# A change to a kernel

A Trainium2 kernel in raw Bass. Each change is traced through the code before it is run; then its result is given, and at the end why.

## The inputs

The reference program's inputs, by name, type and shape:

~~~text
L0_attn_x: float32 [16, 256, 128]
L0_attn_A: float32 [128, 16, 16]
L0_attn_Bp: float32 [128, 16]
L0_attn_Cp: float32 [128, 16]
L0_attn_Dp: float32 [128]
L0_attn_Wg: float32 [128, 128]
L0_attn_bg: float32 [128]
L0_attn_gamma: float32 [128]
L0_attn_beta: float32 [128]
L0_ffn_router_w: float32 [128, 8]
L0_ffn_w1: float32 [8, 128, 512]
L0_ffn_b1: float32 [8, 512]
L0_ffn_w2: float32 [8, 512, 128]
L0_ffn_b2: float32 [8, 128]
L0_ffn_gamma: float32 [8, 128]
L0_ffn_beta: float32 [8, 128]
L1_attn_Wq: float32 [128, 128]
L1_attn_Wk: float32 [128, 128]
L1_attn_Wv: float32 [128, 128]
L1_attn_Wo: float32 [128, 128]
L1_attn_bo: float32 [128]
L1_ffn_U1: float32 [128, 32]
L1_ffn_V1: float32 [32, 512]
L1_ffn_b1: float32 [512]
L1_ffn_U2: float32 [512, 32]
L1_ffn_V2: float32 [32, 128]
L1_ffn_b2: float32 [128]
~~~

## The kernel

This version passes the check below. Parts that the changes do not touch are left out, as marked.

~~~python
from contextlib import ExitStack
import concourse.bass as bass
from concourse import mybir
F32 = mybir.dt.float32
I32 = mybir.dt.int32
ALU = mybir.AluOpType
ACT = mybir.ActivationFunctionType
AXX = mybir.AxisListType.X
P = 128
D = 128
BATCH, SEQ = 16, 256
TILES = BATCH * SEQ // P
GT = 4
GROUPS = TILES // GT
GW = GT * P
N = 16
CH8 = P // N
BLK = D // CH8
E = 8
F = 512
FC = F // P
CHD = D // GROUPS
HPAD = SEQ + P
H, DH = 16, 8
R4 = 4
RANK = 32
TOPK = 2
MQ = 2
MW = MQ * P
MTILES = (TILES * P * TOPK + E * (MW - 1)) // MW
MTILES += MTILES % 2
SLOTS = MTILES * MW
LEAD = 2
ONE = 1
NEWTON = 3
NORM = 2 + 3 + 3 * NEWTON
class Count:
    def __init__(self, eng, sem):
        self.eng, self.sem, self.base, self.n = eng, sem, 0, 0
    def mark(self, ins):
        self.n += 1
        ins.then_inc(self.sem, 1)
    def wait(self):
        self.eng.wait_ge(self.sem, self.base + self.n)
    def enter(self, i, per):
        self.start, self.per = self.base + self.n, per
        self.base, self.n = i * per + self.start, 0
    def leave(self, trips):
        assert self.n == self.per, (self.n, self.per)
        self.base, self.n = self.start + trips * self.per, 0
def two_layer_kernel(nc, x, A, At, BpT, CpT, DpR, WgRw, bg, gamma, beta, w1, b1T, w2, b2, egamma, ebeta,
                     Wq, Wk, Wv, Wo, bo, U1R, V1, fb1T, U2, V2R, fb2, out):
    with ExitStack() as ctx:
        def sb(name, shape):
            return ctx.enter_context(nc.sbuf_tensor(name, shape, F32))
        def sem(name):
            return ctx.enter_context(nc.semaphore(name))
# ... lines 58 to 61 left out
        w1_sb = sb("w1_sb", [P, E, F])
        w2_sb = sb("w2_sb", [P, E, FC, D])
        b1_sb = sb("b1_sb", [P, E, FC])
        eb2 = sb("eb2", [P, E, D])
        egam = sb("egam", [P, E, D])
        ebet = sb("ebet", [P, E, D])
# ... lines 68 to 71 left out
        ident = sb("ident", [P, P])
# ... lines 73 to 75 left out
        M = big[:, 0:BLK * P].rearrange("p (g c) -> p g c", g=BLK)
# ... lines 77 to 86 left out
        h_sb = sb("h_sb", [P, BLK, N])
        zero_sb = sb("zero_sb", [P, P])
        mid = sb("mid", [P, 4096])
        Rbd = mid[:, 0:BLK * P].rearrange("p (g d j) -> p g d j", g=BLK, d=CH8)
        hT = mid[:, 0:2048].rearrange("p (s c t) -> p s c t", s=2, c=FC)
        w1s = mid[:, 2048:3072].rearrange("p (s f) -> p s f", s=2)
        res = mid[:, 3072:3584].rearrange("p (s q d) -> p s q d", s=2, q=MQ)
        eo = mid[:, 3584:4096].rearrange("p (s q d) -> p s q d", s=2, q=MQ)
        b1s = sb("b1s", [P, 2, FC])
        xt = sb("xt", [P, 2, MQ, D])
        xb = sb("xb", [P, 2, MQ, D])
        xT = sb("xT", [P, 2, MW])
        stats = sb("stats", [P, TILES, 6])
        mv = sb("mv", [P, TILES, 2])
        rstd = sb("rstd", [P, TILES])
        ve = sb("ve", [P, TILES])
        sq = sb("sq", [P, TILES])
        mv4 = sb("mv4", [P, GT, 2])
        rstd4 = sb("rstd4", [P, GT])
# ... lines 106 to 116 left out
        eid = ctx.enter_context(nc.sbuf_tensor("eid", [P, MTILES], I32))
        pos = ctx.enter_context(nc.sbuf_tensor("pos", [P, TOPK, TILES], I32))
# ... lines 119 to 153 left out
        S = sb("S", [P, 2, P])
        bank = [ctx.enter_context(nc.psum_tensor(f"bank{i}", [P, 512], F32)) for i in range(8)]
        y1_all = w1_sb[:, :, :].rearrange("p e f -> p (e f)").rearrange("p (t d) -> p t d", d=D)
        y2_all = w2_sb[:, :, :, :].rearrange("p e c d -> p (e c) d")
        slots_in = nc.dram_tensor("slots_in", [SLOTS, D], F32, kind="Internal")
        slots_out = nc.dram_tensor("slots_out", [SLOTS, D], F32, kind="Internal")
        h_dram = nc.dram_tensor("impulse_responses", [D, HPAD], F32, kind="Internal")
# ... lines 161 to 164 left out
        s_w_in = sem("w_in")
# ... lines 166 to 188 left out
        s_counted = sem("counted")
        s_pos_ready = sem("pos_ready")
        s_gap_ready = sem("gap_ready")
        s_gap_exp = sem("gap_exp")
        s_slots_zeroed = sem("slots_zeroed")
        s_scattered = sem("scattered")
        s_xt_in0 = sem("xt_in0")
        s_xt_in1 = sem("xt_in1")
        s_xT_tr = sem("xT_tr")
        s_xT_ready = sem("xT_ready")
        s_w1s_ready = sem("w1s_ready")
        s_xb_ready = sem("xb_ready")
        s_hid_done = sem("hid_done")
        s_hid_ready = sem("hid_ready")
        s_o_done = sem("o_done")
        s_res_ready = sem("res_ready")
        s_e_ready = sem("e_ready")
        s_e_scaled = sem("e_scaled")
        s_st_ready = sem("st_ready")
        s_st_out0 = sem("st_out0")
        s_st_out1 = sem("st_out1")
        s_ssm_done = sem("ssm_done")
        s_y_ready = sem("y_ready")
        s_gathered = sem("gathered")
        s_pool_chain = sem("pool_chain")
        s_dve_chain = sem("dve_chain")
        s_xb1_ready = sem("xb1_ready")
# ... lines 216 to 243 left out
        s_out_done = sem("out_done")
        s_v_ready = sem("v_ready")
        s_tok_done = sem("tok_done")
        s_bias_ready = sem("bias_ready")
        s_small_masks = sem("small_masks")
        s_dve_pace = sem("dve_pace")
        s_pool_pace = sem("pool_pace")
        s_bc_in = sem("bc_in")
        s_first_columns = sem("first_columns")
        s_group_in = [sem(f"group_in{g}") for g in range(GROUPS)]
        s_toep_in = (s_toep_in0, s_toep_in1)
        s_xt_in = (s_xt_in0, s_xt_in1)
        s_st_out = (s_st_out0, s_st_out1)
        block = ctx.enter_context(nc.Block())
        x_t = x.rearrange("(t p) d -> p t d", p=P)
        out_t = out.rearrange("(t p) d -> p t d", p=P)
        @block.sync
        def _(sp):
            sp.dma_start(wg_sb[:, :], WgRw).then_inc(s_wg_in, 16)
# ... lines 263 to 273 left out
            for src, dst in ((gamma, gam_bc), (beta, bet_bc), (bo, bo_bc), (fb2, fb2_bc)):
                sp.dma_start(dst[:, :], src.rearrange("(a d) -> a d", a=1).broadcast_to([P, D])).then_inc(s_const_in, 16)
            sp.dma_start(slots_in.ap().rearrange("(q p) d -> p q d", p=P),
                         zero_sb[:, :].rearrange("p (a d) -> p a d", a=1).broadcast_to([P, SLOTS // P, D])).then_inc(s_slots_zeroed, 16)
            sp.dma_start(b1_sb[:, :, :], b1T).then_inc(s_w_in, 16)
            for src, dst in ((b2, eb2), (egamma, egam), (ebeta, ebet)):
                sp.dma_start(dst[:, :, :], src.rearrange("(a e) d -> a e d", a=1).broadcast_to([P, E, D])).then_inc(s_w_in, 16)
            for k in range(4):
                sp.dma_start(w1_sb[:, 2 * k:2 * k + 2, :], w1.rearrange("e d f -> d e f")[:, 2 * k:2 * k + 2, :]).then_inc(s_w_in, 16)
                sp.dma_start(w2_sb[:, 2 * k:2 * k + 2, :, :],
                             w2.rearrange("e (c f) d -> f e c d", c=FC)[:, 2 * k:2 * k + 2]).then_inc(s_w_in, 16)
            sp.wait_ge(s_h_ready, 1)
            for i in range(CH8):
# ... lines 287 to 295 left out
                if g >= 2:
                    sp.wait_ge(s_ssm_done, g - 1)
                sp.dma_start(toep[g % 2], bass.AP(tensor=h_dram, offset=g * (CHD * HPAD) + 1,
                                                  ap=[[1, P], [HPAD, CHD], [1, SEQ]])).then_inc(s_toep_in[g % 2], 16)
            slots_r = slots_in.ap().rearrange("(j q p) d -> p j q d", q=MQ, p=P)
            slots_w = slots_out.ap().rearrange("(j q p) d -> p j q d", q=MQ, p=P)
            def load(j, p):
                sp.dma_start(xt[:, p, :, :], slots_r[:, bass.ds(j, 1), :, :].rearrange("p a q d -> p (a q) d")).then_inc(s_xt_in[p], 16)
            def store(j, p):
                sp.wait_ge(s_st_ready, j + 1)
                sp.dma_start(slots_w[:, bass.ds(j, 1), :, :].rearrange("p a q d -> p (a q) d"), eo[:, p, :, :]).then_inc(s_st_out[p], 16)
            sp.wait_ge(s_scattered, 16 * TOPK * TILES)
            load(0, 0)
            load(1, 1)
            with sp.Fori(0, MTILES // 2 - 1) as i:
                for p in range(2):
                    sp.wait_ge(s_xT_tr, 2 * i + p + 1)
                    sp.wait_ge(s_xb_ready, 2 * i + p + 1)
                    load(2 * i + p + 2, p)
                    store(2 * i + p, p)
            for p in range(2):
                store(MTILES - 2 + p, p)
            with sp.Fori(0, GROUPS) as g:
                sp.wait_ge(s_out_ready, g + 1 + ONE)
                sp.dma_start(out_t[:, bass.ds(GT * g, GT), :], yo.rearrange("p (q d) -> p q d", q=GT)).then_inc(s_out_done, 16)
            sp.wait_ge(s_out_done, 16 * GROUPS + ONE)
        @block.gpsimd
        def _(pool):
            chain = Count(pool, s_pool_chain)
            for started in (s_sig_ready, s_rev_ready, s_y_ready, s_out_ready, s_am_ready, s_tr_done, s_xn_saved, s_av_done,
                            s_out_done, s_st_out0, s_st_out1):
                pool.sem_inc(started, ONE)
            for started in (s_res_ready, s_o_done):
                pool.sem_inc(started, LEAD)
            pool.memset(zero_sb[:, :], 0.0)
            pool.memset(big[:, :], 0.0).then_inc(s_zeroed, 1)
            pool.memset(ones[:, :], 1.0)
            pool.memset(bg_sb[:, D:], 0.0)
            for t in (ident, flip, causal, same_head, head_sum, mask8, ones_sq):
                last = pool.memset(t[:, :], 1.0)
            chain.mark(last)
            chain.wait()
            def keep(t, view, pattern, base, mult, op):
                pool.affine_select(out=view, in_=view, pattern=pattern, compare_op=op, fill=0.0, base=base,
                                   channel_multiplier=mult)
# ... lines 341 to 365 left out
            with pool.Fori(0, GROUPS) as g:
                pool.wait_ge(s_xn_ready, GT * g + GT)
                pool.sem_inc(s_pool_pace, 1)
                pool.tensor_copy(xn_all[:, bass.ds(GT * g, GT), :], xn[:, :, :]).then_inc(s_xn_saved, 1)
            pool.wait_ge(s_slots_zeroed, 16)
            pool.wait_ge(s_pos_ready, 1)
            pool.wait_ge(s_xn_saved, GROUPS + ONE)
            for t in range(TILES):
                for k in range(TOPK):
                    pool.indirect_dma_start(out=slots_in.ap(), out_offset=bass.IndirectOffsetOnAxis(ap=pos[:, k, t:t + 1], axis=0),
                                            in_=xn_all[:, t, :], in_offset=None).then_inc(s_scattered, 16)
            def prepare(j, k, p):
                e = pool.value_load(eid[0:1, bass.ds(j, 1)], min_val=0, max_val=E - 1)
                pool.wait_ge(s_hid_done, 2 * (j - 1))
                pool.wait_ge(s_hid_ready, j - 1)
                pool.sem_inc(s_pool_pace, 1)
                pool.tensor_copy(w1s[:, p, :], w1_sb[:, bass.ds(e, 1), :].rearrange("p a f -> p (a f)"))
                pool.tensor_copy(b1s[:, p, :], b1_sb[:, bass.ds(e, 1), :].rearrange("p a f -> p (a f)")).then_inc(s_w1s_ready, 1)
                pool.wait_ge(s_xt_in[p], 16 * k + 16)
                pool.wait_ge(s_res_ready, j - 1 + LEAD)
                pool.sem_inc(s_pool_pace, 1)
                pool.tensor_tensor(xb[:, p, :, :], xt[:, p, :, :], eb2[:, bass.ds(e, 1), :].broadcast_to([P, MQ, D]), ALU.add)\
                    .then_inc(s_xb_ready, 1)
            def scale(j, p):
                e = pool.value_load(eid[0:1, bass.ds(j, 1)], min_val=0, max_val=E - 1)
                pool.wait_ge(s_e_ready, j + 1)
                pool.sem_inc(s_pool_pace, 1)
                pool.tensor_tensor(eo[:, p, :, :], eo[:, p, :, :], egam[:, bass.ds(e, 1), :].broadcast_to([P, MQ, D]), ALU.mult)\
                    .then_inc(s_e_scaled, 1)
                pool.wait_ge(s_e_scaled, j + 1)
                pool.sem_inc(s_pool_pace, 1)
                pool.tensor_tensor(eo[:, p, :, :], eo[:, p, :, :], ebet[:, bass.ds(e, 1), :].broadcast_to([P, MQ, D]), ALU.add)\
                    .then_inc(s_st_ready, 1)
            pool.wait_ge(s_w_in, 16 * 12)
            for j in range(2):
                e = pool.value_load(eid[0:1, j:j + 1], min_val=0, max_val=E - 1)
                pool.tensor_copy(w1s[:, j, :], w1_sb[:, bass.ds(e, 1), :].rearrange("p a f -> p (a f)"))
                pool.tensor_copy(b1s[:, j, :], b1_sb[:, bass.ds(e, 1), :].rearrange("p a f -> p (a f)")).then_inc(s_w1s_ready, 1)
                pool.wait_ge(s_xt_in[j], 16)
                pool.tensor_tensor(xb[:, j, :, :], xt[:, j, :, :], eb2[:, bass.ds(e, 1), :].broadcast_to([P, MQ, D]), ALU.add)\
                    .then_inc(s_xb_ready, 1)
            with pool.Fori(0, MTILES // 2 - 1) as i:
                for p in range(2):
                    prepare(2 * i + p + 2, i + 1, p)
                    scale(2 * i + p, p)
            for p in range(2):
                scale(MTILES - 2 + p, p)
            for k in range(2):
                pool.wait_ge(s_st_out[k], 16 * (MTILES // 2) + ONE)
            pool.wait_ge(s_o_done, MTILES + LEAD)
            for g in range(GROUPS):
                for t in range(GT * g, GT * g + GT):
                    for k, dst in enumerate((y1_all, y2_all)):
                        pool.indirect_dma_start(out=dst[:, t, :], out_offset=None, in_=slots_out.ap(),
                                                in_offset=bass.IndirectOffsetOnAxis(ap=pos[:, k, t:t + 1], axis=0)).then_inc(s_group_in[g], 16)
# ... lines 421 to 426 left out
        def _(pe):
            mm = nc.tensor.matmul
            pe.wait_ge(s_a_in, 16 * (2 * CH8 + 1))
            pe.wait_ge(s_first_columns, 2)
            def level(lv):
                k = 2 ** (lv % 4)
                vec, mat = (AiC, Mt) if lv < 4 else (AjB, M)
# ... lines 434 to 458 left out
            with pe.Fori(0, GROUPS) as g:
# ... lines 460 to 463 left out
                pe.wait_ge(s_xnT_ready, g + 1)
                pe.wait_ge(s_sig_ready, 2 * g + ONE)
                for q in range(GT):
                    gp = bank[1 + q // 2][:, (D + E) * (q % 2):(D + E) * (q % 2 + 1)]
                    mm(gp, xnT[:, P * q:P * q + P], wg_sb[:, :], start=True, stop=False)
                    last = mm(gp, ones[:, :], bg_sb[:, :], start=False, stop=True)
                    if q % 2:
                        last.then_inc(s_gate_done, 1)
            pe.wait_ge(s_sig_ready, 2 * GROUPS + ONE)
            level(4)
            level(5)
# ... lines 475 to 487 left out
            with pe.Fori(0, GROUPS // 2) as h:
                for j in range(2):
                    pe.wait_ge(s_xg_ready, 2 * h + j + 1)
                    pe.wait_ge(s_rev_ready, 2 * h + ONE)
                    mm(bank[2 + j][:, :], flip[:, :], xg_all[:, bass.ds(GT * 2 * h + GT * j, GT), :].rearrange("p q d -> p (q d)"),
                       start=True, stop=True).then_inc(s_rev_done, 1)
            pe.wait_ge(s_rev_ready, GROUPS + ONE)
            with pe.Fori(0, GROUPS // 2) as h:
                for b in range(2):
                    yp = bank[4 + b][:, :].rearrange("p (t d) -> p t d", d=CHD)
                    pe.wait_ge(s_toep_in[b], 16 * h + 16)
                    pe.wait_ge(s_y_ready, 2 * h + ONE)
                    for d in range(CHD):
                        ch = bass.ds(2 * CHD * h + (CHD * b + d), 1)
                        mm(yp[:, :, d], toep[b][:, d, 0:P], xg_all[:, :, ch].rearrange("p t a -> p (t a)"),
                           start=True, stop=False, skip_group_check=True)
                        last = mm(yp[:, 1::2, d], toep[b][:, d, P:SEQ], xg_all[:, 0::2, ch].rearrange("p t a -> p (t a)"),
                                  start=False, stop=True, skip_group_check=True)
                    last.then_inc(s_ssm_done, 1)
            def turn(j, k, p):
                pe.wait_ge(s_xt_in[p], 16 * k + 16)
                for q in range(MQ):
                    last = nc.tensor.transpose(bank[6 + p][:, P * q:P * q + P], xt[:, p, q, :], ident[:, :])
                last.then_inc(s_xT_tr, 1)
            def first(j, p):
                pe.wait_ge(s_xT_ready, j + 1)
                pe.wait_ge(s_w1s_ready, j + 1)
                for c in range(FC):
                    last = mm(bank[2 * p + c // 2][:, MW * (c % 2):MW * (c % 2) + MW], w1s[:, p, P * c:P * c + P], xT[:, p, :],
                              start=True, stop=True)
                    if c % 2:
                        last.then_inc(s_hid_done, 1)
            def second(j, p):
                e = pe.value_load(eid[0:1, bass.ds(j, 1)], min_val=0, max_val=E - 1)
                pe.wait_ge(s_hid_ready, j + 1)
                pe.wait_ge(s_res_ready, j - 1 + LEAD)
                for q in range(MQ):
                    for c in range(FC):
                        last = mm(bank[4 + p][:, P * q:P * q + P], hT[:, p, c, P * q:P * q + P],
                                  w2_sb[:, bass.ds(e, 1), c, :].rearrange("p a d -> p (a d)"), start=(c == 0), stop=(c == FC - 1))
                last.then_inc(s_o_done, 1)
            pe.wait_ge(s_w_in, 16 * 12)
            pe.wait_ge(s_y_ready, GROUPS + ONE)
            pe.wait_ge(s_h_ready, 1)
            pe.wait_ge(s_pos_ready, 1)
            turn(0, 0, 0)
            turn(1, 0, 1)
            first(0, 0)
            with pe.Fori(0, MTILES // 2 - 1) as i:
                for p in range(2):
                    pe.wait_ge(s_xT_ready, 2 * i + p + 1)
                    turn(2 * i + p + 2, i + 1, p)
                    first(2 * i + p + 1, 1 - p)
                    second(2 * i + p, p)
            first(MTILES - 1, 1)
            second(MTILES - 2, 0)
            second(MTILES - 1, 1)
            pe.wait_ge(s_l1_in, 160)
            pe.wait_ge(s_small_masks, 1)
            pe.wait_ge(s_res_ready, MTILES + LEAD)
            with pe.Fori(0, GROUPS) as g:
                pe.wait_ge(s_out_ready, g + ONE)
                for q in range(GT):
                    pe.wait_ge(s_n_ready, GT * g + q + 1)
# ... lines 552 to 592 left out
                for q in range(GT):
                    cols = slice(P * q, P * q + P)
                    for r in range(R4):
                        rows = slice(32 * r, 32 * r + 32)
                        pe.wait_ge(s_am_ready, GT * R4 * g + R4 * (q - 1) + r + 1 + ONE if q else GT * R4 * g + ONE)
                        last = mm(bank[r][:, :].rearrange("p (k t) -> p k t", k=R4), KT[rows, cols], QTm[rows, :, cols],
                                  start=True, stop=True)
# ... lines 600 to 605 left out
                    for r in range(R4):
                        rows = slice(32 * r, 32 * r + 32)
                        pe.wait_ge(s_am_ready, GT * R4 * g + R4 * q + r + 1 + ONE)
                        for k in range(R4):
                            last = mm(av[rows, :], Vm[:, q, r, k, :, :].rearrange("p l e -> p (l e)"), Am[:, r, k, :],
# ... lines 611 to 621 left out
        def _(act):
            copy = nc.scalar.copy
            def level(lv):
                k = 2 ** (lv % 4)
                vec = AiC if lv < 4 else AjB
                if lv < 7:
                    for q in range(4):
                        act.wait_ge(s_sq_done, 4 * lv + q + 1)
                        b = bank[2 * (q % 2):2 * (q % 2) + 2]
                        if q == 3:
                            pw = bank[4 + lv % 2][:, 0:BLK * 8].rearrange("p (g k) -> p g k", g=BLK)
                            copy(vec[:, :, k:2 * k], pw[:, :, 0:k]).then_inc(s_p_copied, 1)
                        copy(M[:, 4 * q:4 * q + 4, :], b[0][:, :].rearrange("p (g c) -> p g c", g=4))
                        copy(Mt[:, 4 * q:4 * q + 4, :], b[1][:, :].rearrange("p (g c) -> p g c", g=4)).then_inc(s_m_copied, 1)
                else:
                    act.wait_ge(s_pr_done, 8)
                    pw = bank[4 + lv % 2][:, 0:BLK * 8].rearrange("p (g k) -> p g k", g=BLK)
                    copy(vec[:, :, k:2 * k], pw[:, :, 0:k]).then_inc(s_p_copied, 1)
            for lv in range(4):
                level(lv)
            with act.Fori(0, GROUPS) as g:
                act.wait_ge(s_tr_done, g + 1 + ONE)
                copy(xnT[:, :], bank[0][:, :]).then_inc(s_xnT_ready, 1)
                for j in range(2):
                    act.wait_ge(s_gate_done, 2 * g + j + 1)
                    gp = bank[1 + j][:, 0:2 * (D + E)].rearrange("p (q c) -> p q c", q=2)
                    copy(logits[:, bass.ds(GT * g + 2 * j, 2), :], gp[:, :, D:D + E])
                    nc.scalar.activation(xg_all[:, bass.ds(GT * g + 2 * j, 2), :], gp[:, :, 0:D], ACT.Sigmoid).then_inc(s_sig_ready, 1)
            for lv in range(4, 8):
                level(lv)
            with act.Fori(0, GROUPS // 2) as h:
                for j in range(2):
                    act.wait_ge(s_rev_done, 2 * h + j + 1)
                    copy(xg_all[:, bass.ds(GT * 2 * h + GT * j, GT), :].rearrange("p q d -> p (q d)"), bank[2 + j][:, :]).then_inc(s_rev_ready, 1)
            act.wait_ge(s_gap_ready, 1)
            nc.scalar.activation(gw[:, 1, :], gw[:, 0, :], ACT.Exp).then_inc(s_gap_exp, 1)
            with act.Fori(0, GROUPS // 2) as h:
                for b in range(2):
                    act.wait_ge(s_ssm_done, 2 * h + b + 1)
                    copy(y_all[:, :, bass.ds(2 * CHD * h + CHD * b, CHD)], bank[4 + b][:, :].rearrange("p (t d) -> p t d", d=CHD)).then_inc(s_y_ready, 1)
            def turned(j, p):
                act.wait_ge(s_xT_tr, j + 1)
                copy(xT[:, p, :], bank[6 + p][:, 0:MW]).then_inc(s_xT_ready, 1)
            def hidden(j, p):
                act.wait_ge(s_o_done, j - 1 + LEAD)
                for c in range(FC):
                    if c % 2 == 0:
                        act.wait_ge(s_hid_done, 2 * j + c // 2 + 1)
                    last = nc.scalar.activation(hT[:, p, c, :], bank[2 * p + c // 2][:, MW * (c % 2):MW * (c % 2) + MW], ACT.Gelu,
                                                bias=b1s[:, p, c:c + 1])
                last.then_inc(s_hid_ready, 1)
            turned(0, 0)
            turned(1, 1)
            hidden(0, 0)
            with act.Fori(0, MTILES // 2 - 1) as i:
                for p in range(2):
                    turned(2 * i + p + 2, p)
                    hidden(2 * i + p + 1, 1 - p)
            hidden(MTILES - 1, 1)
            with act.Fori(0, GROUPS) as g:
                act.wait_ge(s_n_tr, g + 1)
                copy(xnT[:, :], bank[4][:, :]).then_inc(s_n_T, 1)
                for i, (ex, re) in enumerate(((Eq, Rq), (Ek, Rk))):
                    act.wait_ge(s_qkv_done, 3 * g + i + 1)
                    nc.scalar.activation(ex, bank[5 + i][:, :], ACT.Exp)
                    nc.scalar.activation(re, bank[5 + i][:, :], ACT.Relu).then_inc(s_ekv_ready, 1)
                act.wait_ge(s_qk_ready, 2 * g + 1)
                for k in range(R4):
                    nc.scalar.activation(QTm[:, k, :], QT, ACT.Copy, scale=head_pick[:, k:k + 1]).then_inc(s_qtm_ready, 1)
                act.wait_ge(s_qkv_done, 3 * g + 3)
                copy(PT, bank[7][:, :]).then_inc(s_pt_ready, 1)
                for j in range(2):
                    act.wait_ge(s_tok_done, 2 * g + j + 1)
                    kv = bank[j][:, :].rearrange("p (q a d) -> p q a d", q=2, a=2)
                    half = slice(256 * j, 256 * j + 256)
                    nc.scalar.activation(Ekt[:, half].rearrange("p (q d) -> p q d", q=2), kv[:, :, 0, :], ACT.Exp)
                    nc.scalar.activation(Rkt[:, half].rearrange("p (q d) -> p q d", q=2), kv[:, :, 0, :], ACT.Relu)
                    copy(Vtok[:, half].rearrange("p (q d) -> p q d", q=2), kv[:, :, 1, :]).then_inc(s_v_ready, 1)
                act.wait_ge(s_hf_done, g + 1)
                for c in range(FC):
                    last = nc.scalar.activation(Hf[:, c, :], bank[c][:, :], ACT.Gelu_apprx_tanh, bias=fb1_sb[:, c:c + 1])
                last.then_inc(s_hf_ready, 1)
                act.wait_ge(s_qf_done, g + 1)
                copy(QfT, bank[7][:, :]).then_inc(s_qf_ready, 1)
                act.wait_ge(s_zT_done, g + 1)
                copy(zr, bank[6][:, :]).then_inc(s_zr_ready, 1)
        @block.vector
        def _(dve):
            v = nc.vector
            chain = Count(dve, s_dve_chain)
            def inverse_root(out, var, eps):
                w = var.shape[1]
                a, b = ve[:, 0:w], sq[:, 0:w]
# ... lines 715 to 720 left out
                for _ in range(NEWTON):
# ... lines 722 to 726 left out
                    chain.wait()
            def layer_norm(src, n, mean_var, root, eps):
                dve.sem_inc(s_dve_pace, 1)
                for q in range(n):
                    last = v.bn_stats(stats[:, q, :], src(q))
                chain.mark(last)
                chain.wait()
                dve.sem_inc(s_dve_pace, 1)
                for q in range(n):
                    last = v.bn_aggr(mean_var[:, q, :], stats[:, q, :])
                chain.mark(last)
                chain.wait()
                inverse_root(root, mean_var[:, 0:n, 1], eps)
# ... lines 740 to 763 left out
            def best(lg, mx, onehot):
                chain.mark(v.tensor_reduce(mx[:, :], lg, AXX, ALU.max))
                chain.wait()
                chain.mark(v.tensor_tensor(onehot, lg, bc(mx), ALU.is_ge))
                chain.wait()
                chain.mark(v.tensor_tensor(onehot, onehot, rk, ALU.mult))
                chain.wait()
                chain.mark(v.tensor_reduce(m3[:, :], onehot, AXX, ALU.max))
                chain.wait()
                chain.mark(v.tensor_tensor(onehot, rk, bc(m3), ALU.is_equal))
                chain.wait()
# ... lines 775 to 784 left out
            def running_sum(a, b, n):
                step = 1
                while step < n:
                    v.tensor_copy(b[:, 0:step], a[:, 0:step])
                    chain.mark(v.tensor_tensor(b[:, step:n], a[:, step:n], a[:, 0:n - step], ALU.add))
                    chain.wait()
                    a, b, step = b, a, 2 * step
                return a
# ... lines 793 to 820 left out
            for e in range(E - 1):
                chain.mark(v.scalar_tensor_tensor(out=eidf[:, :], in0=starts[:, :], scalar=end[:, e:e + 1], in1=eidf[:, :], op0=ALU.is_ge, op1=ALU.add))
                chain.wait()
            v.tensor_copy(eid[:, :], eidf[:, :]).then_inc(s_pos_ready, 1)
            dve.wait_ge(s_p_copied, 8)
            for g in range(BLK):
# ... lines 827 to 833 left out
            v.tensor_copy(h_sb[:, :, 1:N], hp[:, :, 1:N])
            v.tensor_tensor(h_sb[:, :, 0], hp[:, :, 0], dp1[:, :], ALU.add).then_inc(s_h_ready, 1)
            dve.wait_ge(s_gap_exp, 1)
            chain.mark(v.tensor_scalar(m3[:, :], gw[:, 1, :], 1.0, None, ALU.add))
            chain.wait()
            chain.mark(v.reciprocal(gw[:, 0, :], m3[:, :]))
            chain.wait()
            chain.mark(v.tensor_tensor(gw[:, 1, :], gw[:, 1, :], gw[:, 0, :], ALU.mult))
            start = chain.base + chain.n
            with dve.Fori(0, MTILES // 2) as i:
                chain.base, chain.n = i * (2 * NORM) + start, 0
                for p in range(2):
                    j = 2 * i + p
                    dve.wait_ge(s_o_done, j + 1 + LEAD)
                    dve.wait_ge(s_xb_ready, j + 1)
                    v.tensor_tensor(res[:, p, :, :], bank[4 + p][:, 0:MW].rearrange("p (q d) -> p q d", q=MQ), xb[:, p, :, :], ALU.add)\
                        .then_inc(s_res_ready, 1)
                    dve.wait_ge(s_res_ready, j + 1 + LEAD)
                    layer_norm(lambda q: res[:, p, q, :], MQ, mv4, rstd4[:, 0:MQ], 1e-6)
                    dve.wait_ge(s_st_out[p], 16 * i + ONE)
                    for q in range(MQ):
                        last = v.tensor_scalar(eo[:, p, q, :], res[:, p, q, :], mv4[:, q, 0:1], rstd4[:, q:q + 1], ALU.subtract, ALU.mult)
                    last.then_inc(s_e_ready, 1)
            chain.base, chain.n = start + MTILES * NORM, 0
            dve.wait_ge(s_y_ready, GROUPS + ONE)
            dve.wait_ge(s_const_in, 64)
            layer_norm(lambda q: y_all[:, q, :], TILES, mv, rstd[:, :], 1e-5)
            v.memset(Vm, 0.0)
            chain.mark(v.tensor_tensor(bo_bc[:, :], bo_bc[:, :], fb2_bc[:, :], ALU.add))
            chain.wait()
            start = chain.base + chain.n
            with dve.Fori(0, GROUPS) as g:
# ... lines 866 to 888 left out
                for q in range(GT):
                    v.tensor_scalar(xn[:, q, :], one(x_all, q), mv4[:, q, 0:1], rstd4[:, q:q + 1], ALU.subtract, ALU.mult).then_inc(s_n_ready, 1)
                dve.wait_ge(s_n_ready, GT * g + GT)
                chain.mark(v.tensor_tensor(xs, xs, row(bo_bc), ALU.add))
                for i, (ex, re, to) in enumerate(((Eq, Rq, QT), (Ek, Rk, KT))):
                    dve.wait_ge(s_ekv_ready, 2 * g + i + 1)
                    v.scalar_tensor_tensor(out=to, in0=ex, scalar=1.0, in1=re, op0=ALU.min, op1=ALU.add).then_inc(s_qk_ready, 1)
                dve.wait_ge(s_v_ready, 2 * g + 2)
                v.scalar_tensor_tensor(out=Ktok, in0=Ekt, scalar=1.0, in1=Rkt, op0=ALU.min, op1=ALU.add).then_inc(s_kt_ready, 1)
                for q in range(GT):
                    full_v = Vm[:, q, :, :, :, :].rearrange("p r k l e -> p r (k l) e")
# ... lines 900 to 902 left out
                dve.wait_ge(s_kc_done, g + 1)
                v.tensor_tensor(prod, QT, bank[5][:, :], ALU.mult).then_inc(s_prod_ready, 1)
                dve.wait_ge(s_st_done, g + 1)
                v.tensor_tensor(S[:, :, :], bank[4][:, 0:2 * P].rearrange("p (b c) -> p b c", b=2),
                                same_head[:, :].rearrange("p (a c) -> p a c", a=1).broadcast_to([P, 2, P]), ALU.mult).then_inc(s_s_ready, 1)
                dve.wait_ge(s_den_done, g + 1)
                zf = zt[:, :, :].rearrange("p q h -> p (q h)")
# ... lines 910 to 927 left out
def kernel(**inputs):
# ... lines 929 to 964 left out
    for name, t in laid:
        t = np.ascontiguousarray(t)
        arrays[f"in_{name}"] = t
        args.append(nc.dram_tensor(f"in_{name}", t.shape, F32, kind="ExternalInput").ap())
    out = nc.dram_tensor("out_x", (TILES * P, D), F32, kind="ExternalOutput").ap()
# ... lines 970 to 973 left out
~~~

## The check

Each version is built for the chip and then run in the instruction-level simulator with its race detector on. The run must end, and the outputs must be finite and agree with the reference within bounds. A version can fail by a data race, a semaphore race, a deadlock, NaN or inf, wrong values, a read of memory that it has not written, or a refusal by the build. The simulator fills memory that was never written with NaN and refuses most reads of bytes that still belong to an earlier tile.

## Change 1, to the kernel above

~~~diff
--- before.py
+++ after.py
@@ -28,7 +28,7 @@
 MQ = 2
 MW = MQ * P
 MTILES = (TILES * P * TOPK + E * (MW - 1)) // MW
-MTILES += MTILES % 2
+MTILES += -MTILES % 4
 SLOTS = MTILES * MW
 LEAD = 2
 ONE = 1
@@ -90,11 +90,10 @@
         Rbd = mid[:, 0:BLK * P].rearrange("p (g d j) -> p g d j", g=BLK, d=CH8)
         hT = mid[:, 0:2048].rearrange("p (s c t) -> p s c t", s=2, c=FC)
         w1s = mid[:, 2048:3072].rearrange("p (s f) -> p s f", s=2)
-        res = mid[:, 3072:3584].rearrange("p (s q d) -> p s q d", s=2, q=MQ)
-        eo = mid[:, 3584:4096].rearrange("p (s q d) -> p s q d", s=2, q=MQ)
-        b1s = sb("b1s", [P, 2, FC])
-        xt = sb("xt", [P, 2, MQ, D])
-        xb = sb("xb", [P, 2, MQ, D])
+        eo = mid[:, 3072:4096].rearrange("p (s q d) -> p s q d", s=4, q=MQ)
+        res = sb("res", [P, 2, MQ, D])
+        xt = sb("xt", [P, 4, MQ, D])
+        xb = sb("xb", [P, 4, MQ, D])
         xT = sb("xT", [P, 2, MW])
         stats = sb("stats", [P, TILES, 6])
         mv = sb("mv", [P, TILES, 2])
@@ -192,8 +191,6 @@
         s_gap_exp = sem("gap_exp")
         s_slots_zeroed = sem("slots_zeroed")
         s_scattered = sem("scattered")
-        s_xt_in0 = sem("xt_in0")
-        s_xt_in1 = sem("xt_in1")
         s_xT_tr = sem("xT_tr")
         s_xT_ready = sem("xT_ready")
         s_w1s_ready = sem("w1s_ready")
@@ -205,8 +202,6 @@
         s_e_ready = sem("e_ready")
         s_e_scaled = sem("e_scaled")
         s_st_ready = sem("st_ready")
-        s_st_out0 = sem("st_out0")
-        s_st_out1 = sem("st_out1")
         s_ssm_done = sem("ssm_done")
         s_y_ready = sem("y_ready")
         s_gathered = sem("gathered")
@@ -248,12 +243,13 @@
         s_small_masks = sem("small_masks")
         s_dve_pace = sem("dve_pace")
         s_pool_pace = sem("pool_pace")
+        s_act_pace = sem("act_pace")
         s_bc_in = sem("bc_in")
         s_first_columns = sem("first_columns")
         s_group_in = [sem(f"group_in{g}") for g in range(GROUPS)]
         s_toep_in = (s_toep_in0, s_toep_in1)
-        s_xt_in = (s_xt_in0, s_xt_in1)
-        s_st_out = (s_st_out0, s_st_out1)
+        s_xt_in = [sem(f"xt_in{r}") for r in range(4)]
+        s_st_out = [sem(f"st_out{r}") for r in range(4)]
         block = ctx.enter_context(nc.Block())
         x_t = x.rearrange("(t p) d -> p t d", p=P)
         out_t = out.rearrange("(t p) d -> p t d", p=P)
@@ -299,22 +295,26 @@
                                                   ap=[[1, P], [HPAD, CHD], [1, SEQ]])).then_inc(s_toep_in[g % 2], 16)
             slots_r = slots_in.ap().rearrange("(j q p) d -> p j q d", q=MQ, p=P)
             slots_w = slots_out.ap().rearrange("(j q p) d -> p j q d", q=MQ, p=P)
-            def load(j, p):
-                sp.dma_start(xt[:, p, :, :], slots_r[:, bass.ds(j, 1), :, :].rearrange("p a q d -> p (a q) d")).then_inc(s_xt_in[p], 16)
-            def store(j, p):
+            def load(j, r):
+                sp.dma_start(xt[:, r, :, :], slots_r[:, bass.ds(j, 1), :, :].rearrange("p a q d -> p (a q) d")).then_inc(s_xt_in[r], 16)
+            def store(j, r):
                 sp.wait_ge(s_st_ready, j + 1)
-                sp.dma_start(slots_w[:, bass.ds(j, 1), :, :].rearrange("p a q d -> p (a q) d"), eo[:, p, :, :]).then_inc(s_st_out[p], 16)
+                sp.dma_start(slots_w[:, bass.ds(j, 1), :, :].rearrange("p a q d -> p (a q) d"), eo[:, r, :, :]).then_inc(s_st_out[r], 16)
+            def refill(j, r):
+                sp.wait_ge(s_xT_tr, j + 1)
+                sp.wait_ge(s_xb_ready, j + 1)
+                load(j + 4, r)
             sp.wait_ge(s_scattered, 16 * TOPK * TILES)
-            load(0, 0)
-            load(1, 1)
-            with sp.Fori(0, MTILES // 2 - 1) as i:
-                for p in range(2):
-                    sp.wait_ge(s_xT_tr, 2 * i + p + 1)
-                    sp.wait_ge(s_xb_ready, 2 * i + p + 1)
-                    load(2 * i + p + 2, p)
-                    store(2 * i + p, p)
-            for p in range(2):
-                store(MTILES - 2 + p, p)
+            for r in range(4):
+                load(r, r)
+            for r in range(4):
+                refill(r, r)
+            with sp.Fori(0, MTILES // 4 - 2) as i:
+                for r in range(4):
+                    refill(4 * i + r + 4, r)
+                    store(4 * i + r, r)
+            for j in range(MTILES - 8, MTILES):
+                store(j, j % 4)
             with sp.Fori(0, GROUPS) as g:
                 sp.wait_ge(s_out_ready, g + 1 + ONE)
                 sp.dma_start(out_t[:, bass.ds(GT * g, GT), :], yo.rearrange("p (q d) -> p q d", q=GT)).then_inc(s_out_done, 16)
@@ -323,9 +323,9 @@
         def _(pool):
             chain = Count(pool, s_pool_chain)
             for started in (s_sig_ready, s_rev_ready, s_y_ready, s_out_ready, s_am_ready, s_tr_done, s_xn_saved, s_av_done,
-                            s_out_done, s_st_out0, s_st_out1):
+                            s_out_done, *s_st_out):
                 pool.sem_inc(started, ONE)
-            for started in (s_res_ready, s_o_done):
+            for started in (s_res_ready, s_o_done, s_e_ready):
                 pool.sem_inc(started, LEAD)
             pool.memset(zero_sb[:, :], 0.0)
             pool.memset(big[:, :], 0.0).then_inc(s_zeroed, 1)
@@ -374,44 +374,37 @@
                 for k in range(TOPK):
                     pool.indirect_dma_start(out=slots_in.ap(), out_offset=bass.IndirectOffsetOnAxis(ap=pos[:, k, t:t + 1], axis=0),
                                             in_=xn_all[:, t, :], in_offset=None).then_inc(s_scattered, 16)
-            def prepare(j, k, p):
+            def prepare(j, k, r):
                 e = pool.value_load(eid[0:1, bass.ds(j, 1)], min_val=0, max_val=E - 1)
-                pool.wait_ge(s_hid_done, 2 * (j - 1))
-                pool.wait_ge(s_hid_ready, j - 1)
+                pool.wait_ge(s_xt_in[r], 16 * k + 16)
+                if not isinstance(j, int):
+                    pool.wait_ge(s_res_ready, j - 3 + LEAD)
+                    pool.sem_inc(s_pool_pace, 1)
+                pool.tensor_tensor(xb[:, r, :, :], xt[:, r, :, :], eb2[:, bass.ds(e, 1), :].broadcast_to([P, MQ, D]), ALU.add)\
+                    .then_inc(s_xb_ready, 1)
+            def scale(j, r):
+                e = pool.value_load(eid[0:1, bass.ds(j, 1)], min_val=0, max_val=E - 1)
+                pool.wait_ge(s_e_ready, j + 1 + LEAD)
                 pool.sem_inc(s_pool_pace, 1)
-                pool.tensor_copy(w1s[:, p, :], w1_sb[:, bass.ds(e, 1), :].rearrange("p a f -> p (a f)"))
-                pool.tensor_copy(b1s[:, p, :], b1_sb[:, bass.ds(e, 1), :].rearrange("p a f -> p (a f)")).then_inc(s_w1s_ready, 1)
-                pool.wait_ge(s_xt_in[p], 16 * k + 16)
-                pool.wait_ge(s_res_ready, j - 1 + LEAD)
-                pool.sem_inc(s_pool_pace, 1)
-                pool.tensor_tensor(xb[:, p, :, :], xt[:, p, :, :], eb2[:, bass.ds(e, 1), :].broadcast_to([P, MQ, D]), ALU.add)\
-                    .then_inc(s_xb_ready, 1)
-            def scale(j, p):
-                e = pool.value_load(eid[0:1, bass.ds(j, 1)], min_val=0, max_val=E - 1)
-                pool.wait_ge(s_e_ready, j + 1)
-                pool.sem_inc(s_pool_pace, 1)
-                pool.tensor_tensor(eo[:, p, :, :], eo[:, p, :, :], egam[:, bass.ds(e, 1), :].broadcast_to([P, MQ, D]), ALU.mult)\
+                pool.tensor_tensor(eo[:, r, :, :], eo[:, r, :, :], egam[:, bass.ds(e, 1), :].broadcast_to([P, MQ, D]), ALU.mult)\
                     .then_inc(s_e_scaled, 1)
                 pool.wait_ge(s_e_scaled, j + 1)
                 pool.sem_inc(s_pool_pace, 1)
-                pool.tensor_tensor(eo[:, p, :, :], eo[:, p, :, :], ebet[:, bass.ds(e, 1), :].broadcast_to([P, MQ, D]), ALU.add)\
+                pool.tensor_tensor(eo[:, r, :, :], eo[:, r, :, :], ebet[:, bass.ds(e, 1), :].broadcast_to([P, MQ, D]), ALU.add)\
                     .then_inc(s_st_ready, 1)
             pool.wait_ge(s_w_in, 16 * 12)
-            for j in range(2):
-                e = pool.value_load(eid[0:1, j:j + 1], min_val=0, max_val=E - 1)
-                pool.tensor_copy(w1s[:, j, :], w1_sb[:, bass.ds(e, 1), :].rearrange("p a f -> p (a f)"))
-                pool.tensor_copy(b1s[:, j, :], b1_sb[:, bass.ds(e, 1), :].rearrange("p a f -> p (a f)")).then_inc(s_w1s_ready, 1)
-                pool.wait_ge(s_xt_in[j], 16)
-                pool.tensor_tensor(xb[:, j, :, :], xt[:, j, :, :], eb2[:, bass.ds(e, 1), :].broadcast_to([P, MQ, D]), ALU.add)\
-                    .then_inc(s_xb_ready, 1)
-            with pool.Fori(0, MTILES // 2 - 1) as i:
-                for p in range(2):
-                    prepare(2 * i + p + 2, i + 1, p)
-                    scale(2 * i + p, p)
-            for p in range(2):
-                scale(MTILES - 2 + p, p)
-            for k in range(2):
-                pool.wait_ge(s_st_out[k], 16 * (MTILES // 2) + ONE)
+            for j in range(4):
+                prepare(j, 0, j)
+            with pool.Fori(0, MTILES // 4 - 1) as i:
+                for b in range(2):
+                    for r in (2 * b, 2 * b + 1):
+                        scale(4 * i + r, r)
+                    for r in (2 * b, 2 * b + 1):
+                        prepare(4 * i + r + 4, i + 1, r)
+            for r in range(4):
+                scale(MTILES - 4 + r, r)
+            for r in range(4):
+                pool.wait_ge(s_st_out[r], 16 * (MTILES // 4) + ONE)
             pool.wait_ge(s_o_done, MTILES + LEAD)
             for g in range(GROUPS):
                 for t in range(GT * g, GT * g + GT):
@@ -504,10 +497,10 @@
                         last = mm(yp[:, 1::2, d], toep[b][:, d, P:SEQ], xg_all[:, 0::2, ch].rearrange("p t a -> p (t a)"),
                                   start=False, stop=True, skip_group_check=True)
                     last.then_inc(s_ssm_done, 1)
-            def turn(j, k, p):
-                pe.wait_ge(s_xt_in[p], 16 * k + 16)
+            def turn(j, k, r):
+                pe.wait_ge(s_xt_in[r], 16 * k + 16)
                 for q in range(MQ):
-                    last = nc.tensor.transpose(bank[6 + p][:, P * q:P * q + P], xt[:, p, q, :], ident[:, :])
+                    last = nc.tensor.transpose(bank[6 + r % 2][:, P * q:P * q + P], xt[:, r, q, :], ident[:, :])
                 last.then_inc(s_xT_tr, 1)
             def first(j, p):
                 pe.wait_ge(s_xT_ready, j + 1)
@@ -533,15 +526,19 @@
             turn(0, 0, 0)
             turn(1, 0, 1)
             first(0, 0)
-            with pe.Fori(0, MTILES // 2 - 1) as i:
-                for p in range(2):
-                    pe.wait_ge(s_xT_ready, 2 * i + p + 1)
-                    turn(2 * i + p + 2, i + 1, p)
-                    first(2 * i + p + 1, 1 - p)
-                    second(2 * i + p, p)
-            first(MTILES - 1, 1)
-            second(MTILES - 2, 0)
-            second(MTILES - 1, 1)
+            with pe.Fori(0, MTILES // 4 - 1) as i:
+                for r in range(4):
+                    pe.wait_ge(s_xT_ready, 4 * i + r + 1)
+                    turn(4 * i + r + 2, i + (r + 2) // 4, (r + 2) % 4)
+                    first(4 * i + r + 1, (r + 1) % 2)
+                    second(4 * i + r, r % 2)
+            for j in range(MTILES - 4, MTILES):
+                if j + 2 < MTILES:
+                    pe.wait_ge(s_xT_ready, j + 1)
+                    turn(j + 2, (j + 2) // 4, (j + 2) % 4)
+                if j + 1 < MTILES:
+                    first(j + 1, (j + 1) % 2)
+                second(j, j % 2)
             pe.wait_ge(s_l1_in, 160)
             pe.wait_ge(s_small_masks, 1)
             pe.wait_ge(s_res_ready, MTILES + LEAD)
@@ -662,20 +659,29 @@
             def turned(j, p):
                 act.wait_ge(s_xT_tr, j + 1)
                 copy(xT[:, p, :], bank[6 + p][:, 0:MW]).then_inc(s_xT_ready, 1)
+            def weights(j, p):
+                e = act.value_load(eid[0:1, bass.ds(j, 1)], min_val=0, max_val=E - 1)
+                copy(w1s[:, p, :], w1_sb[:, bass.ds(e, 1), :].rearrange("p a f -> p (a f)")).then_inc(s_w1s_ready, 1)
             def hidden(j, p):
+                e = act.value_load(eid[0:1, bass.ds(j, 1)], min_val=0, max_val=E - 1)
                 act.wait_ge(s_o_done, j - 1 + LEAD)
                 for c in range(FC):
                     if c % 2 == 0:
                         act.wait_ge(s_hid_done, 2 * j + c // 2 + 1)
+                        act.sem_inc(s_act_pace, 1)
                     last = nc.scalar.activation(hT[:, p, c, :], bank[2 * p + c // 2][:, MW * (c % 2):MW * (c % 2) + MW], ACT.Gelu,
-                                                bias=b1s[:, p, c:c + 1])
+                                                bias=b1_sb[:, bass.ds(e, 1), c])
                 last.then_inc(s_hid_ready, 1)
-            turned(0, 0)
-            turned(1, 1)
+            act.wait_ge(s_w_in, 16 * 12)
+            act.wait_ge(s_pos_ready, 1)
+            for j in range(2):
+                turned(j, j)
+                weights(j, j)
             hidden(0, 0)
             with act.Fori(0, MTILES // 2 - 1) as i:
                 for p in range(2):
                     turned(2 * i + p + 2, p)
+                    weights(2 * i + p + 2, p)
                     hidden(2 * i + p + 1, 1 - p)
             hidden(MTILES - 1, 1)
             with act.Fori(0, GROUPS) as g:
@@ -840,21 +846,26 @@
             chain.wait()
             chain.mark(v.tensor_tensor(gw[:, 1, :], gw[:, 1, :], gw[:, 0, :], ALU.mult))
             start = chain.base + chain.n
-            with dve.Fori(0, MTILES // 2) as i:
+            with dve.Fori(0, MTILES // 4) as i:
                 chain.base, chain.n = i * (2 * NORM) + start, 0
-                for p in range(2):
-                    j = 2 * i + p
-                    dve.wait_ge(s_o_done, j + 1 + LEAD)
-                    dve.wait_ge(s_xb_ready, j + 1)
-                    v.tensor_tensor(res[:, p, :, :], bank[4 + p][:, 0:MW].rearrange("p (q d) -> p q d", q=MQ), xb[:, p, :, :], ALU.add)\
-                        .then_inc(s_res_ready, 1)
-                    dve.wait_ge(s_res_ready, j + 1 + LEAD)
-                    layer_norm(lambda q: res[:, p, q, :], MQ, mv4, rstd4[:, 0:MQ], 1e-6)
-                    dve.wait_ge(s_st_out[p], 16 * i + ONE)
-                    for q in range(MQ):
-                        last = v.tensor_scalar(eo[:, p, q, :], res[:, p, q, :], mv4[:, q, 0:1], rstd4[:, q:q + 1], ALU.subtract, ALU.mult)
-                    last.then_inc(s_e_ready, 1)
-            chain.base, chain.n = start + MTILES * NORM, 0
+                for b in range(2):
+                    for p in range(2):
+                        j = 4 * i + 2 * b + p
+                        dve.wait_ge(s_o_done, j + 1 + LEAD)
+                        dve.wait_ge(s_xb_ready, j + 1)
+                        dve.wait_ge(s_e_ready, j - 1 + LEAD)
+                        v.tensor_tensor(res[:, p, :, :], bank[4 + p][:, 0:MW].rearrange("p (q d) -> p q d", q=MQ), xb[:, 2 * b + p, :, :],
+                                        ALU.add).then_inc(s_res_ready, 1)
+                    dve.wait_ge(s_res_ready, 4 * i + 2 * b + 2 + LEAD)
+                    layer_norm(lambda q: res[:, q // MQ, q % MQ, :], 2 * MQ, mv4, rstd4[:, :], 1e-6)
+                    for p in range(2):
+                        r = 2 * b + p
+                        dve.wait_ge(s_st_out[r], 16 * i + ONE)
+                        for q in range(MQ):
+                            last = v.tensor_scalar(eo[:, r, q, :], res[:, p, q, :], mv4[:, MQ * p + q, 0:1],
+                                                   rstd4[:, MQ * p + q:MQ * p + q + 1], ALU.subtract, ALU.mult)
+                        last.then_inc(s_e_ready, 1)
+            chain.base, chain.n = start + MTILES // 4 * 2 * NORM, 0
             dve.wait_ge(s_y_ready, GROUPS + ONE)
             dve.wait_ge(s_const_in, 64)
             layer_norm(lambda q: y_all[:, q, :], TILES, mv, rstd[:, :], 1e-5)
~~~

### Trace

1. Hunks in order.
- `MTILES`: (8192 + 2040) // 256 = 39; old 40, new 39 + (-39 % 4) = 40. Shapes unchanged.
- `eo` takes four slots in `mid[:, 3072:4096]`; `res` is its own tensor; `b1s` removed; `xt`, `xb` four slots.
- `s_xt_in`, `s_st_out` four each; `s_act_pace` new.
- SP: 4 loads, 4 refills, loop of 8 trips, 8 tail stores.
- Pool: pre-increments `*s_st_out` by ONE, `s_e_ready` by LEAD; weight copies leave; order scale, scale, prepare, prepare.
- PE: `turn` uses `bank[6 + r % 2]`; loop of 9 trips plus tail.
- ACT: new `weights` copy into `w1s`; bias read from `b1_sb` at runtime index `e`; two new waits.
- DVE: two tiles per `layer_norm`; new `s_e_ready` wait; chain counts.

2. Counts. SP loads 0..7, then 8..39 in the loop (last trip i = 7, r = 3: refill(35) loads 39); stores 0..31, then 32..39. Each `s_xt_in[r]` reaches 160, each `s_st_out[r]` 161, matching `16 * (MTILES // 4) + ONE`. PE turn index k: i = 0, r = 2 gives tile 4, k = 1, slot 0, wait 32. Last loop turn is tile 37, k = 9; the tail turns 38, 39 with k = 9. `first` covers 0..39, `second` 0..39. Pool prepares 0..39, scales 0..39. DVE chain: 10 trips of 2 * NORM, and 40 // 4 * 2 * NORM = 20 * NORM agrees. Width 4 fits `mv4`, `rstd4` (GT = 4); `inverse_root` is partly left out. `s_e_ready` waits in `scale` carry the new LEAD.

3. Can the new order deadlock? SP trip i: refill(j + 4) needs turn(j + 4) and prepare(j + 4), then store(j). Pool issues prepare(4) after scale(0), scale(1), which need DVE pair 0, needing second(0), second(1). second(1) needs `s_res_ready >= 2`, met by LEAD. second(2) needs res 0, made before the norm. DVE pair (4,5) needs `s_st_out[0] >= 17`: store(0) follows refill(4): turn(4), prepare(4), both available. store(1) follows refill(5): prepare(5) needs `s_res_ready >= 4` (res 1), done. Pair (6,7) needs store(2), store(3), behind prepare(6), prepare(7), behind scale(2), scale(3): available. load(8) comes from refill(4). Tail: store(32) needs only scale(32). No cycle appears.

4. Slot reuse, one wait each.
- `xt`: load(j + 4) waits turn(j) and prepare(j), its two readers.
- `xb`: prepare(j) waits `s_res_ready >= j - 1`; less LEAD, j - 3 tiles done, including j - 4. For j = 4 that is res 0.
- `eo`: DVE write for trip i waits 16i + 1, the store of j - 4, itself behind `s_st_ready`.
- `res`: write j waits `s_e_ready >= j + 1`, so eo(j - 2) finished reading.
- `bank[4 + p]`: second(j) waits res(j - 2). `bank[6 + r % 2]`: turn(j + 2) waits `s_xT_ready >= j + 1`; parity of r equals parity of the tile.
- DMA semaphores: a second load on `s_xt_in[r]` is issued only after both waiters of the first finished; store(j + 4) follows DVE's wait on store(j).

5. `mv4`, `rstd4`, `stats` between pairs. Pair (0,1) ends with eo writes reading `mv4`. Pair (2,3) waits `s_e_ready >= 3` for j = 2 and `>= 4` for j = 3, so both eo groups completed before `bn_aggr` rewrites `mv4`. Ordered.

6. New aliasing in `mid`. `eo` covers bytes that `res` and `eo` held before; `Rbd` lies in 0:2048, apart from `w1s` at 2048:3072. The later views are left out. Their users sit behind `s_group_in` gathers, issued after Pool's `s_st_out` waits, by the printed lines only in part. First reads: `res`, `xt`, `xb`, `eo` slots are each written under their name first. Growth: res +2 KiB, xt +2 KiB, xb +2 KiB per partition; the total cannot be formed.

7. `w1s` now written by ACT. Does weights(j + 2, p) overwrite slot p while first(j) reads it? ACT trip i = 0, p = 0: turned(2), weights(2, 0), hidden(1). Before them hidden(0) waited `s_hid_done >= 1` and `>= 2`, the increments on first(0)'s matmuls c = 1 and c = 3. For p = 1: weights(3, 1) follows hidden(1), waiting `>= 4`, end of first(1). Last trip i = 18: weights(39, 1) follows hidden(37). In general hidden(j) precedes weights(j + 2). The Trainium skill, "PSUM — Partial Sum Buffer", states that matmuls complete in program order, so the c = 3 increment covers all four. The read side: `first` waits `s_w1s_ready >= j + 1`, one increment per `weights`, 40 in all from one engine. Closed by `act.wait_ge(s_hid_done, ...)`.

8. Waits removed from Pool: `s_hid_done` (step 7 replaces it) and `s_hid_ready` (guarded `b1s`, now gone). Does `y1_all`, aliasing `w1_sb`, get gathered while ACT reads `w1_sb`? Pool waits `s_o_done >= 42`: second(39) follows hidden(39), after first(39), after weights(39). Covered. `eid` on ACT: `act.wait_ge(s_pos_ready, 1)` precedes every `value_load`; `w1_sb`, `b1_sb` are behind `s_w_in >= 192`. The first write of `w1s` follows turned(0), later than Pool's earlier position is needed.

9. Operand legality of the new ACT instructions. The copy reads SBUF `w1_sb` at a register offset along the free dimension, shape [P, 512] to [P, 512]; ACT already uses `bass.ds` on stream operands (`logits[:, bass.ds(...)]`), there with loop values. The bias `b1_sb[:, bass.ds(e, 1), c]` has shape [P, 1], fp32, offset e * 4 + c, at most 31 of 32. The Trainium skill, "ScalarE: Activation LUTs", lists the bias as an immediate or a per-partition pointer operand. Can that pointer carry a register offset? The Trainium skill does not say. No printed activation in the passing code does so, and `b1s` existed there to give a static bias address. This stays open. Register use: ACT gains four `value_load`s per loop body and four outside; PE holds two per body plus two in the tail more than before; no limit is stated.

10. `s_act_pace` is only incremented in the printed lines, never waited. `prepare` with integer j skips the `s_res_ready` wait for first uses of the four slots, where no earlier reader exists.

11. Weighing. Counts, cycles and slot reuse all close on quoted waits. The riskiest new access is the `weights` write into `w1s`, closed by `act.wait_ge(s_hid_done, 2 * j + c // 2 + 1)` in the preceding `hidden`. Open risks are a build refusal of the register-indexed bias, SBUF space after 6 KiB of growth, and register pressure; none follows from a printed line. The forecast is a pass, with a refusal by the build as the likeliest alternative.

Verdict before the run: it passes the check (chance of passing: 62 in 100).

### Result

The version passed the check.

## Why change 1 passed

A near version failed with a data race:

~~~text
RaceCondition: Single-core race (core 0)
WRITE(res) without proper synchronization with prior op READ(res) which is DVE instruction #219, but this WRITE is only synchronized with DVE instructions through #218.
Prior Instruction I-3605 : DVE TensorScalarPtr wait:S[st_out0]>=R[DVE_tmp_3602] out=[dt.float32@mid_set+3072:[[4096, 128], [1, 128]]] in=[dt.float32@res_set:[[512, 128], [1, 128]], dt.float32@mv4_set:[[8, 128], [1, 1]], dt.float32@rstd4_set:[[4, 128], [1, 1]]] op0=AluOpType.subtract reverse0=False op1=AluOpType.mult reverse1=False apply_transpose=False is_tensor_scalar_addr=False is_scalar_tensor_tensor=False is_tensor_tensor_scan=False negate_second_output=False 
[cut]
~~~

From that version to this one:

~~~diff
--- before.py
+++ after.py
@@ -326,5 +326,5 @@
                             s_out_done, *s_st_out):
                 pool.sem_inc(started, ONE)
-            for started in (s_res_ready, s_o_done):
+            for started in (s_res_ready, s_o_done, s_e_ready):
                 pool.sem_inc(started, LEAD)
             pool.memset(zero_sb[:, :], 0.0)
@@ -385,5 +385,5 @@
             def scale(j, r):
                 e = pool.value_load(eid[0:1, bass.ds(j, 1)], min_val=0, max_val=E - 1)
-                pool.wait_ge(s_e_ready, j + 1)
+                pool.wait_ge(s_e_ready, j + 1 + LEAD)
                 pool.sem_inc(s_pool_pace, 1)
                 pool.tensor_tensor(eo[:, r, :, :], eo[:, r, :, :], egam[:, bass.ds(e, 1), :].broadcast_to([P, MQ, D]), ALU.mult)\
@@ -854,4 +854,5 @@
                         dve.wait_ge(s_o_done, j + 1 + LEAD)
                         dve.wait_ge(s_xb_ready, j + 1)
+                        dve.wait_ge(s_e_ready, j - 1 + LEAD)
                         v.tensor_tensor(res[:, p, :, :], bank[4 + p][:, 0:MW].rearrange("p (q d) -> p q d", q=MQ), xb[:, 2 * b + p, :, :],
                                         ALU.add).then_inc(s_res_ready, 1)
~~~

The weak place was `res`. The change normalises two tiles per `layer_norm`, so the next pair's `tensor_tensor` into `res[:, p, :, :]` comes straight after the `tensor_scalar` instructions that read `res`. `dve.wait_ge(s_e_ready, j - 1 + LEAD)` orders them. For j = 2 it needs 3, which is LEAD 2 plus tile 0's increment, attached to that tile's last read. The pre-increment keeps j = 0 and j = 1 from blocking, and `scale` adds LEAD to match.

The near version lacks the wait. Its message names I-3605, waiting on `st_out0`, writing `mid_set+3072` and reading `res_set`: the first `eo` write of slot 0. The racing write is cut from the message and is likely that of j = 2. It was synchronised through #218, one short of #219.

The rule comes from the message: a write after a read on the same engine, here DVE, needs synchronization covering the read. The Trainium skill, "VectorE: DVE Perf Modes", measures the read-after-write hazard; the effect on a chip was not run.

In the earlier kernel the other slot's tile lay in between, and its `dve.wait_ge(s_res_ready, j + 1 + LEAD)` on a later DVE instruction covered the reads.

The trace in hindsight. Step 4 decided it: "`res`: write j waits `s_e_ready >= j + 1`" names the wait whose absence raced, and step 5's values 3 and 4 recount correctly. Step 11 ranked the `w1s` write as riskiest; the near run points to `res`.

The result settles step 9's doubts and step 6's on space for the build and the simulator: the bias `b1_sb[:, bass.ds(e, 1), c]`, the added `value_load`s and the 6 KiB of growth were accepted. The bias on a chip was not run.

Step 2 (`inverse_root`) and step 6 (later views of `mid`) rested on left-out lines. Step 9's reason for `b1s` was a guess.

To carry over. When a raw Bass change batches tiles so that a buffer's next write directly follows its last read on the same engine, check whether a semaphore wait that used to sit between them is still there, and find a wait or an explicit drain that covers the read.
